# A change to a kernel

A Trainium2 kernel in raw Bass. Each change is traced through the code before it is run; then its result is given, and at the end why.

## The inputs

From the reference program:

~~~python
kernel_name = 'mk_gnn_resnorm_d2_gnn_r8_24be26'
~~~

The reference program's inputs, by name, type and shape:

~~~text
x: float32 [12500, 64]
src: int32 [212500]
dst: int32 [212500]
edge_attr_16: float32 [212500, 16]
L0_gnn_W1: float32 [144, 64]
L0_gnn_b1: float32 [64]
L0_gnn_W2: float32 [144, 64]
L0_gnn_b2: float32 [64]
L0_gnn_W3: float32 [144, 64]
L0_gnn_b3: float32 [64]
L1_gnn_W_edge: float32 [2, 64, 16]
L1_gnn_b_edge: float32 [2, 64]
L1_gnn_W_pre: float32 [2, 64, 192]
L1_gnn_b_pre: float32 [2, 64]
L1_gnn_W_post: float32 [2, 64, 1024]
L1_gnn_b_post: float32 [2, 64]
L1_gnn_W_lin: float32 [2, 64, 64]
L1_gnn_b_lin: float32 [2, 64]
L1_gnn_bn_gamma: float32 [2, 64]
L1_gnn_bn_beta: float32 [2, 64]
~~~

## The kernel

This version passes the check below. Parts that the changes do not touch are left out, as marked.

~~~python
from contextlib import ExitStack
import numpy as np
import concourse.bass as bass
from concourse import mybir
F32 = mybir.dt.float32
I32 = mybir.dt.int32
I16 = mybir.dt.int16
BF16 = mybir.dt.bfloat16
F16 = mybir.dt.float16
ALU = mybir.AluOpType
ACT = mybir.ActivationFunctionType
AX_X = mybir.AxisListType.X
N, E, D, FE = 12500, 212500, 64, 16
P = 128
G = 8
GE = G * P
SLOTS = 4
NG = -(-E // (GE * SLOTS)) * SLOTS
EP = NG * GE
CH = 512
NCH = -(-N // CH)
NP = NCH * CH
assert N + P <= NP
B = CH // P
BLOCKS = -(-N // P)
QUAD = 4
# ... lines 27 to 29 left out
KC = D + 3 * FE + 1
GC = 11
HALF = "PEPEPEP"
TURN = 2 * len(HALF)
POS_P = [p for p in range(TURN) if HALF[p % len(HALF)] == "P"]
POS_E = [p for p in range(TURN) if HALF[p % len(HALF)] == "E"]
NQ = len(POS_E)
KT = 11
HALVES = 2 * KT
NGC = TURN * KT
NE = NQ * KT
GEC = GC * P
COLS = NGC * GC
# ... lines 43 to 45 left out
WIN = 11
HI_A = 46
HI_B = BLOCKS - 2 * HI_A
SUB_B = 6
WX = 4
PARTS = 3 * D
# ... lines 52 to 56 left out
LAYERS = 2
def gate(eng):
    eng.nop(nofuse=True)
class Chip:
# ... lines 61 to 63 left out
    def scope(self, ctx):
# ... lines 65 to 67 left out
        sb = lambda name, shape, dt=F32: ctx.enter_context(nc.sbuf_tensor(name + tag, shape, dt))
        ps = lambda name, shape, dt=F32: ctx.enter_context(nc.psum_tensor(name + tag, shape, dt))
        sems = []
        def sem(name):
            sems.append(nc.alloc_semaphore(name + tag))
            return sems[-1]
# ... lines 74 to 89 left out
class WeightSteps:
# ... lines 91 to 121 left out
        for to, of in self.loads:
            eng.dma_start(to, of).then_inc(self.s_w, 16)
    def tensor(self, pe, ident):
# ... lines 125 to 131 left out
        for n, (k, m, rows) in enumerate(self.parts):
            at = self.wo[:, 6 * k + 2 * m:6 * k + 2 * m + rows // D, :].rearrange("f b c -> f (b c)")
# ... lines 134 to 139 left out
    def scalar(self, nc, act, own):
# ... lines 141 to 150 left out
        for n, (k, m, rows) in enumerate(self.parts):
            to = lambda half: w.post[half, m, k * D:(k + 1) * D]
# ... lines 153 to 166 left out
def prepare(chip, x_pad, src_cols, dst_pad, dst_cols, heads, col_ends, col_heads, firsts, slot_heads, flags, parts,
# ... lines 168 to 172 left out
    with ExitStack() as ctx:
        sb, ps, sem = chip.scope(ctx)
# ... lines 175 to 179 left out
        first = sb("first", [P, NG], I32)
# ... lines 181 to 197 left out
        base = sb("base", [1, NGC], I32)
# ... lines 199 to 204 left out
        rows = sb("rows", [1, 2, NG], I32)
# ... lines 206 to 242 left out
        dense = lambda t: groups(t[:, 0:COLS])[:, :, 1::2, :]
        @block.sync
        def _(sp):
# ... lines 246 to 251 left out
            sp.dma_start(base[:, :], firsts).then_inc(s_small, 16)
# ... lines 253 to 271 left out
            count = 32
# ... lines 273 to 278 left out
            sp.wait_ge(s_kept, count)
# ... lines 280 to 282 left out
        def _(pool):
            iota = lambda out, pattern, base, step: pool.iota(out, pattern, base=base, channel_multiplier=step,
                                                              allow_small_or_imprecise_dtypes=True)
            pool.memset(chip.ident[:, :], 0.0).then_inc(s_zero, 1)
# ... lines 287 to 291 left out
            iota(place[:, :], [[-FE, G]], 0, 1).then_inc(s_place, 1)
            pool.wait_ge(s_zero, 1)
            pool.affine_select(out=chip.ident[:, :], in_=chip.ident[:, :], compare_op=ALU.not_equal,
                               fill=1.0, base=0, pattern=[[-1, P]], channel_multiplier=1).then_inc(s_ident, 1)
# ... lines 296 to 300 left out
        def _(v):
# ... lines 302 to 376 left out
            slots = chip.slots[:, 1:].rearrange("p (h s) -> p h s", s=NQ // 2)
# ... lines 378 to 428 left out
        def _(pe):
# ... lines 430 to 435 left out
        def _(act):
# ... lines 437 to 439 left out
            act.dma_start(first[:, :], heads[0:1, :].broadcast_to([P, NG])).then_inc(s_nxt, 16)
            act.dma_start(nxt[:, :], dst_cols[1][:, 0:NG * G]).then_inc(s_nxt, 16)
            def highest(n):
                act.wait_ge(s_x[n % 2], 16 * (n // 2 + 1))
                nc.scalar.copy(piece(n, 0), xs[:, n % 2]).then_inc(s_high, 1)
            def middle(n):
                act.wait_ge(s_rest, n + 1)
                nc.scalar.copy(piece(n, 1), xs[:, n % 2]).then_inc(s_mid, 1)
# ... lines 448 to 473 left out
        before = load_entry(chip, eng, 1, entry, 0, NG * NP // P)
# ... lines 475 to 480 left out
        before = read(row + 1, 0, NGC * most)
        with eng.Fori(1, turns) as n:
            body(n, eng.snap((before + n).with_bounds(min_val=1, max_val=NGC * most)))
def finished_quads(chip, eng, k, body, ready=None):
# ... lines 485 to 491 left out
class DegreeSteps:
    def __init__(self, sb, sem, acc, rows):
        self.counts, self.rows = acc[KC - 1:KC, :], rows
        self.d = sb("degrees", [P, 8, NP // P])
        self.one = sb("one", [P, 1])
        self.s_cnt, self.s_in, self.s_max, self.s_log, self.s_rows, self.s_out = (
            sem(f"s_deg_{n}") for n in ("cnt", "in", "max", "log", "rows", "out"))
    def view(self, n):
        return self.rows[n].rearrange("(p r) -> p r", p=P)
    def scalar(self, nc, act):
        d = self.d
        act.dma_start(self.rows[0].rearrange("(a n) -> a n", a=1), self.counts).then_inc(self.s_cnt, 16)
# ... lines 504 to 524 left out
def conv_pass(chip, layer, table, src_cols, ea_cols, W, bias, out_rows, degree_rows=None):
    nc = chip.nc
    acc, hs, adj = chip.acc, chip.hs, chip.adj
    first, last = layer == 0, layer == LAYERS
    hots = list(range(TURN)) if first else POS_P
    H = len(hots)
    nth = {pos: n for n, pos in enumerate(hots)}
    M = KC if first else D
    WINDOWS, BASE = (0 if first else 2), 4
# ... lines 534 to 565 stand in the diff
        p_part = ps("p_part", [P, CH])
        p_node = ps("p_node", [P, CH])
        s_idx = [sem(f"s_idx{p}") for p in range(len(POS_P))]
        s_row = [sem(f"s_row{r}") for r in range(SLOTS)]
        s_w = sem("s_w")
        s_pick = sem("s_pick")
# ... lines 572 to 577 stand in the diff
        s_added_x = sem("s_added_x")
        s_near = sem("s_near")
        s_code = sem("s_code")
        s_pair = sem("s_pair")
        s_count = sem("s_count")
        s_adj = sem("s_adj")
        s_adj_end = sem("s_adj_end")
        s_z = sem("s_z")
        s_zs = sem("s_zs")
        s_to_window = sem("s_to_window")
        s_dense = sem("s_dense")
        s_dense_added = sem("s_dense_added")
# ... lines 590 to 594 left out
        s_far_zs = sem("s_far_zs")
# ... lines 596 to 606 left out
        s_nodes = sem("s_nodes")
# ... lines 608 to 611 left out
        degrees = DegreeSteps(sb, sem, acc, degree_rows) if degree_rows is not None else None
        far_turns = lambda eng, k, q, body: repeats(
            eng, chip.eregs, 0, k * NQ + q, body, BLOCKS * P // WX + 1)
        more_windows = lambda eng, k, pos, body: repeats(
            eng, chip.cregs, WINDOWS, k * TURN + (pos + 1), body, NP // P)
        done_with = lambda pos: [q for q, p in enumerate(POS_E) if p + 1 == pos]
        dense_before = lambda pos: sum(p + 1 < pos for p in POS_E)
        @block.sync
        def _(sp):
            def load_ea(k, n):
                sp.dma_start(ea[:, n % 2], ea_cols[:, bass.ds(k * (TURN * GC) + n * GC, GC), :])\
                  .then_inc(s_ea[n % 2], 16)
            def store(n):
# ... lines 625 to 627 left out
                sp.dma_start(out_rows[bass.ds(n * (QUAD * P), QUAD * P), :].rearrange("(c p) f -> p c f", p=P),
                             out[:, bass.ds((n & 1) * QUAD, QUAD), :]).then_inc(s_out, 16)
            if first:
                for n in (0, 1):
                    load_ea(0, n)
            else:
                sp.dma_start(hs[:, :, :], table.rearrange("(c p) f -> p c f", p=P)).then_inc(s_hs, 16)
            with sp.Fori(0, KT) as k:
                for pos in range(TURN):
                    if first:
                        sp.wait_ge(s_ea_step, k * (4 * TURN) + (4 * pos + 4))
# ... lines 639 to 642 left out
                    if pos == TURN - 1:
                        finished_quads(chip, sp, 2 * k, store)
            finished_quads(chip, sp, 2 * KT - 1, store)
            sp.wait_ge(s_out, 32 + 16 * QUADS)
        @block.gpsimd
        def _(pool):
            with pool.Fori(0, KT) as k:
                for p in range(len(POS_P)):
                    pool.wait_ge(s_idx[p], k + 1)
                    if p < SLOTS:
                        pool.wait_ge(s_hot, k * H + (nth[POS_P[p + SLOTS]] + 3))
                    else:
                        pool.wait_ge(s_hot, k * H + (nth[POS_P[p - SLOTS]] + 3 + H))
# ... lines 656 to 683 stand in the diff
                    u = 2 * SLOTS
# ... lines 685 to 702 stand in the diff
                        pe.wait_ge(s_pair, k * EM + (m + 1))
                        pe.wait_ge(s_adj, k * EM + (m + 1))
                        if i == 0:
                            pe.wait_ge(s_adj_end, k * (2 * NQ) + (2 * q + 1))
                        if i == SUB_B:
                            pe.wait_ge(s_adj_end, k * (2 * NQ) + (2 * q + 2))
                        gate(pe)
                        b = i % SUB_B
                        pe.matmul(p_end[:, b * (HI_B * WIN):(b + 1) * (HI_B * WIN)], low_hot[:, q % 2, i, :],
                                  high_hot[:, m % 2, SPLIT:], start=True, stop=True)
                        for a in range(2):
                            mm = pe.matmul(p_count[:, m % 2, a, 0:BANK], low_hot[:, q % 2, i, :],
                                           high_hot[:, m % 2, a * BANK:(a + 1) * BANK], start=True, stop=True)
                        mm.then_inc(s_count, 1)
                    if i == 0:
                        pe.wait_ge(s_adj, k * EM + (q * GC + 2))
                        pe.wait_ge(s_adj_end, k * (2 * NQ) + (2 * q + 1))
                        gate(pe)
# ... lines 721 to 735 stand in the diff
                    for i in range(GC):
                        pe.wait_ge(s_far_pair, x * GC + (i + 1 - GC))
# ... lines 738 to 744 stand in the diff
                    for hi in range(BLOCKS):
                        mm = pe.matmul(p_z[0:WX, 0:PARTS], far_adj[:, hi, :], hs[:, hi, :],
                                       start=(hi == 0), stop=(hi == BLOCKS - 1))
                    mm.then_inc(s_far_z, 1)
# ... lines 749 to 755 stand in the diff
                    gate(pe)
                far_turns(pe, k, q, far_body)
            def convolve(n):
                for b in range(QUAD):
                    for m in range(3):
                        at = hs[:, bass.ds(n * QUAD + b, 1), m * D:(m + 1) * D].rearrange("p a f -> p (a f)")
                        mm = pe.matmul(p_z[0:D, b * P:(b + 1) * P], at, chip.identb[:, :], start=(m == 0), stop=(m == 2))
                mm.then_inc(s_turned, 1)
# ... lines 764 to 766 left out
                for b in range(QUAD):
                    mm = pe.matmul(p_part[:, b * (D + 1):(b + 1) * (D + 1)], sums[:, b * P:(b + 1) * P], wsum[:, :],
                                   start=True, stop=True)
                mm.then_inc(s_sums, 1)
# ... lines 771 to 773 left out
                for b in range(QUAD):
                    mm = pe.matmul(p_node[:, b * D:(b + 1) * D], h_t[:, b * P:(b + 1) * P], wa[:, :], start=True, stop=True)
                mm.then_inc(s_own, 1)
                pe.wait_ge(s_part_s, n + 2)
                gate(pe)
            pe.wait_ge(s_w, 16 * 6)
            pe.wait_ge(s_pick, 1)
            if not first:
                pe.wait_ge(s_hs, 16)
            with pe.Fori(0, KT) as k:
                for pos in range(TURN):
# ... lines 785 to 805 stand in the diff
            finished_quads(chip, pe, 2 * KT - 1, convolve)
        @block.scalar
        def _(act):
            for p, pos in enumerate(POS_P):
                nc.scalar.copy(idx[:, p, :], chip.src[:, pos * GC:(pos + 1) * GC]).then_inc(s_idx[p], 1)
            act.dma_start(wa[:, :], W[0:D, :]).then_inc(s_w, 16)
            act.dma_start(wsum[0:D, 0:D], W[D:2 * D, :]).then_inc(s_w, 16)
            for n in range(3):
                act.dma_start(wsum[D + n * FE:D + (n + 1) * FE, 0:D], W[2 * D:, :]).then_inc(s_w, 16)
            act.dma_start(wsum[KC - 1:KC, 0:D], bias.rearrange("(a f) -> a f", a=1)).then_inc(s_w, 16)
            nc.scalar.copy(wsum[:, D:], chip.ident[0:KC, KC - 1:KC]).then_inc(s_pick, 1)
            if degrees:
                degrees.scalar(nc, act)
            def evacuate(k, q):
                for i in range(GC):
                    m = q * GC + i
                    act.wait_ge(s_count, k * EM + (m + 3))
# ... lines 823 to 837 stand in the diff
                nc.scalar.copy(sums[:, :], acc[0:KC, bass.ds(n * (QUAD * P), QUAD * P)]).then_inc(s_sums_in, 1)
                act.wait_ge(s_turned, n + 1)
                nc.scalar.copy(h_t[:, :], p_z[0:D, 0:QUAD * P]).then_inc(s_h_t, 1)
                act.wait_ge(s_sums, n + 2)
                act.wait_ge(s_conv, n + 1)
                nc.scalar.copy(part_s[:, :, :].rearrange("p b f -> p (b f)"), p_part[:, 0:QUAD * (D + 1)])\
                  .then_inc(s_part_s, 1)
            def half(k, pos):
                h, groups, heavy = (2 * k - 1, k * TURN, k * NQ) if pos is None else (2 * k, k * TURN + 7, k * NQ + NQ // 2)
                added = k * H + 1 if pos is None else k * H + (nth[6] + 2)
                def summed():
                    count = lambda regs, row, entry, most: act.snap((
                        act.value_load(regs[0:1, row, bass.ds(entry, 1)], min_val=1, max_val=most)
                        + act.value_load(regs[0:1, row + 1, bass.ds(entry, 1)], min_val=0, max_val=NGC * most)
                    ).with_bounds(min_val=1, max_val=NGC * most))
                    more = count(chip.cregs, WINDOWS, groups, NP // P)
                    far_more = count(chip.eregs, 0, heavy, BLOCKS * P // WX + 1)
                    act.wait_ge(s_added, added)
                    act.wait_ge(s_added_x, more)
                    act.wait_ge(s_dense_added, heavy + 2)
                    act.wait_ge(s_far_added, far_more)
                finished_quads(chip, act, h, stage, summed)
            with act.Fori(0, KT) as k:
# ... lines 861 to 878 stand in the diff
            far_turns(act, KT, 0, lambda _, x: far_body(0, x))
            half(KT, None)
        @block.vector
        def _(v):
            def place_of(k, n):
                return k * TURN + (hots[n] + 2) if n < H else k * TURN + (TURN + hots[n - H] + 2)
            def build_hot(k, n):
                places = chip.place[:, bass.ds(place_of(k, n), 1), :].rearrange("p a j -> p (a j)")
                return v.tensor_tensor(hot[:, n % 2], chip.ramp16[:, :].unsqueeze(1).broadcast_to([P, GC, P]),
                                       places.unsqueeze(2).broadcast_to([P, GC, P]), ALU.is_equal)
            def build_beyond(n, m):
                for j in range(GC):
                    ins = v.tensor_scalar(hot[:, n % 2, j, :], chip.ramp16[:, :], near[:, j:j + 1],
# ... lines 892 to 899 stand in the diff
                v.wait_ge(s_ea_step, count + 1)
                v.tensor_tensor(ea[:, b], ea[:, b], part(0), ALU.subtract).then_inc(s_ea_step, 1)
                v.wait_ge(s_ea_step, count + 2)
# ... lines 903 to 909 stand in the diff
            def window(base, n, width=P):
                at = v.snap((base + n * width).with_bounds(min_val=0, max_val=NP - P))
                return bass.ds(at, P)
# ... lines 913 to 932 stand in the diff
                m = q * GC + i
                if i == 0:
                    at = bass.ds(k * NQ + (q + 1), 1)
                    gate(v)
                    digits = chip.lo[:, at, :].rearrange("p a j -> p (a j)")
                    v.tensor_copy(code[:, q % 2, :].unsqueeze(1), chip.code[:, at, :]).then_inc(s_code, 1)
                    v.tensor_tensor(low_hot[:, q % 2], chip.ramp16[:, :].unsqueeze(1).broadcast_to([P, GC, P]),
                                    digits.unsqueeze(2).broadcast_to([P, GC, P]), ALU.is_equal)
                    v.wait_ge(s_code, k * NQ + (q + 1))
                v.wait_ge(s_count, k * EM + (m + 1))
                v.tensor_scalar(high_hot[:, m % 2, :], chip.iota16[:, :], code[:, q % 2, i:i + 1], None, ALU.is_equal)\
                 .then_inc(s_pair, 1)
            def evacuate_end(k, q, part):
                i, n = (0, SUB_B) if part == 0 else (SUB_B, GC - SUB_B)
                v.wait_ge(s_count, k * EM + (q * GC + i + n + 2))
                to = adj[:, q % 2, 2 * HI_A:, i * WIN:(i + n) * WIN].rearrange("p h (s w) -> p s h w", w=WIN)
# ... lines 949 to 955 stand in the diff
                to = lambda m: acc[0:D, window(base, m, WX)]
                v.wait_ge(s_dense, k * NQ + (q + 1))
                v.wait_ge(s_added, added)
                v.wait_ge(s_dense_added, k * NQ + (q + 1))
                v.tensor_tensor(to(0), to(0), p_node[0:D, 0:P], ALU.add).then_inc(s_dense_added, 1)
                col = lambda n: far[:, n, :]
                group = k * TURN + (POS_E[q - 1] + 2 if q else POS_E[-1] + 2 - TURN)
                def far_body(m, x):
                    step = lambda n: v.wait_ge(s_far, x * 6 + (n - 6))
                    v.wait_ge(s_dense_added, k * NQ + (q + 2))
                    gate(v)
                    v.tensor_scalar(col(0).unsqueeze(1), chip.place[:, bass.ds(group, 1), :],
                                    chip.shifts[:, bass.ds((m - 1) >> 5, 1)],
                                    chip.near_shifts[:, bass.ds((m - 1) & 31, 1)], ALU.add, ALU.add).then_inc(s_far, 1)
                    v.tensor_scalar(col(1).unsqueeze(1), chip.code[:, bass.ds(k * NQ + q, 1), :], -float(WX),
                                    float(1 - WX), ALU.mult, ALU.add)
                    v.tensor_copy(col(5).unsqueeze(1), chip.lo[:, bass.ds(k * NQ + q, 1), :])
                    step(1)
                    v.tensor_scalar(col(2), col(0), 0.0, None, ALU.is_ge).then_inc(s_far, 1)
                    step(2)
                    v.scalar_tensor_tensor(out=col(2), in0=col(0), scalar=float(WX), in1=col(2),
                                           op0=ALU.is_lt, op1=ALU.mult).then_inc(s_far, 1)
                    v.tensor_tensor(col(3), col(1), col(0), ALU.add).then_inc(s_far, 1)
                    step(4)
                    v.tensor_tensor(col(4), col(3), col(2), ALU.mult).then_inc(s_far, 1)
                    step(5)
                    v.tensor_scalar(col(4), col(4), -1.0, None, ALU.add).then_inc(s_far, 1)
                    step(6)
                    for i in range(GC):
                        if i:
# ... lines 986 to 992 stand in the diff
                    v.wait_ge(s_far_added, x + 1)
                far_turns(v, k, q, far_body)
            def rows(n):
                to = out[:, bass.ds((n & 1) * QUAD, QUAD), :]
                part = lambda m: out[:, bass.ds((n & 1) * QUAD, QUAD), m * D:(m + 1) * D]
                own = p_node[:, 0:QUAD * D].rearrange("p (b f) -> p b f", b=QUAD)
# ... lines 999 to 1001 left out
                v.tensor_tensor(conv[:, :, :], own, part_s[:, :, D:D + 1].broadcast_to([P, QUAD, D]), ALU.mult)\
                 .then_inc(s_step, 1)
                v.wait_ge(s_out, n * 16 + 16)
                if last:
                    v.wait_ge(s_step, n + 1)
                    gate(v)
                    v.tensor_tensor(to, conv[:, :, :], part_s[:, :, 0:D], ALU.add).then_inc(s_conv, 1)
                    v.wait_ge(s_conv, n + 2)
                    v.memset(scratch[:, 0:1], 0.0).then_inc(s_h, 1)
                    return
                v.wait_ge(s_step, n * 4 + 1)
                v.tensor_tensor(conv[:, :, :], conv[:, :, :], part_s[:, :, 0:D], ALU.add).then_inc(s_conv, 1)
                v.wait_ge(s_conv, n + 2)
                gate(v)
                v.tensor_scalar(part(0), conv[:, :, :], 0.0, None, ALU.max).then_inc(s_step, 1)
                v.wait_ge(s_step, n * 4 + 2)
                gate(v)
                v.scalar_tensor_tensor(out=conv[:, :, :], in0=conv[:, :, :], scalar=0.0, in1=part(0),
# ... lines 1020 to 1022 left out
                v.tensor_copy(part(1), conv[:, :, :]).then_inc(s_step, 1)
                v.wait_ge(s_step, n * 4 + 4)
                gate(v)
                v.tensor_tensor(part(2), conv[:, :, :], part(1), ALU.subtract).then_inc(s_h, 1)
            def nodes(h):
                finished_quads(chip, v, h, rows)
                v.memset(scratch[:, 1:2], 0.0).then_inc(s_nodes, 1)
            begun = ((s_hot, H), (s_count, 2), (s_adj, 2), (s_adj_end, 1), (s_dense_added, 1), (s_added_x, 1),
                     (s_far_added, 1), (s_sums, 1), (s_part_s, 1), (s_conv, 1), (s_out, 32), (s_nodes, 1))
# ... lines 1032 to 1043 stand in the diff
            with v.Fori(0, KT) as k:
                for pos in range(TURN):
                    if pos in POS_P:
# ... lines 1047 to 1067 stand in the diff
                                evacuate_end(k, q, 0)
                        evacuate_end(k, q, 1)
            place_slots(KT, 0)
            finish_dense(KT, 0, KT * H + 1)
            nodes(2 * KT - 1)
def pipeline(eng, *stages):
    deep = max(lag for lag, _ in stages)
    start = deep + 2
    pairs = (NCH - start) // 2
    def turn(t):
        for lag, body in stages:
            if 0 <= t - lag < NCH:
                body(t - lag, (t - lag) % 2, (t - lag) // 2)
    for t in range(start):
        turn(t)
# ... lines 1083 to 1087 left out
    for t in range(start + 2 * pairs, NCH + deep):
        turn(t)
# ... lines 1090 to 1097 left out
def spread(row, c, parts):
    return row[bass.ds(c * CH, CH)].rearrange("(a n) -> a n", a=1).broadcast_to([parts, CH])
def final_count(i):
    return 16 * ((NCH + 1 - i) // 2)
def rows_of(t, c):
    return t[bass.ds(c * CH, CH), :].rearrange("(b p) f -> p b f", p=P)
def residual_norm(chip, a, b_rows, out_rows, w=None, q_rows=None, a_rows=None):
# ... lines 1105 to 1107 left out
    with ExitStack() as ctx:
        sb, ps, sem = chip.scope(ctx)
# ... lines 1110 to 1140 left out
        def _(sp):
# ... lines 1142 to 1158 left out
        def _(pool):
            def load(c, i, n):
                reused(pool, s_turn, c)
                gate(pool)
                pool.tensor_copy(x_in[:, i], b[:, bass.ds(c * B, B), :]).then_inc(s_in, 1)
# ... lines 1164 to 1171 left out
        def _(pe):
            def turn(c, i, n):
                pe.wait_ge(s_in, c + 1)
                reused(pe, s_xt, c)
                gate(pe)
                for m in range(B):
                    t = pe.transpose(p_x[:, i, m * P:(m + 1) * P], x_in[:, i, m, :], chip.ident[:, :])
                t.then_inc(s_turn, 1)
# ... lines 1180 to 1190 left out
        def _(act):
# ... lines 1192 to 1201 left out
            def copy_x(c, i, n):
                act.wait_ge(s_turn, c + 1)
                reused(act, s_q, c)
                nc.scalar.copy(x_t[:, i, :], p_x[:, i, :]).then_inc(s_xt, 1)
# ... lines 1206 to 1213 left out
        def _(v):
# ... lines 1215 to 1220 left out
            def center(n):
                v.wait_ge(s_a[n], 16 if a_rows is None else 32)
# ... lines 1223 to 1241 left out
def pna_pass(chip, w, q_rows, src_cols, ea_blocks, flags):
    nc = chip.nc
    acc = chip.acc2
    with ExitStack() as ctx:
        sb, ps, sem = chip.scope(ctx)
        idx = sb("idx", [P, SLOTS, G], I32)
        data = sb("data", [P, SLOTS, G, D])
# ... lines 1249 to 1253 left out
        hot = sb("hot", [P, 2, 2, G, P])
        scratch = sb("scratch", [1, 8])
# ... lines 1256 to 1259 left out
        part = ps("part", [P, 2, 2, P])
# ... lines 1261 to 1274 left out
        s_part = sem("s_part")
        s_added = sem("s_added")
        s_hot_x = sem("s_hot_x")
        s_part_x = sem("s_part_x")
        s_added_x = sem("s_added_x")
# ... lines 1280 to 1288 left out
        def _(sp):
# ... lines 1290 to 1308 left out
        def _(pool):
# ... lines 1310 to 1320 left out
        def _(pe):
# ... lines 1322 to 1345 left out
            def sum_stage(e, slot, turn=None):
                par = slot % 2
                turn_back(e, par)
                pe.wait_ge(s_hot, e + 1)
                pe.wait_ge(s_added, e + 1)
# ... lines 1351 to 1365 left out
            def body(k, r, has_next):
# ... lines 1367 to 1369 left out
                def turn():
                    pe.wait_ge(s_split, i + 1)
                    gate(pe)
                    for j in range(G):
                        m = pe.transpose(p_turn[:, j * P:(j + 1) * P],
                                         t3[:, r, j, 0:2, :].rearrange("p b f -> p (b f)"), chip.ident[:, :])
                    m.then_inc(s_turn, 1)
# ... lines 1377 to 1382 left out
        def _(act):
# ... lines 1384 to 1407 left out
        def _(v):
# ... lines 1409 to 1414 left out
            def add(base, n, x):
                at = v.snap((base + n * P).with_bounds(min_val=0, max_val=NP - P))
                return v.tensor_tensor(acc[:, :, bass.ds(at, P)], acc[:, :, bass.ds(at, P)], part[:, x], ALU.add)
            def finish(e, par):
                base = load_entry(chip, v, 2, e, 0, N)
                v.wait_ge(s_part, e + 1)
                v.wait_ge(s_added, e + 1)
                add(base, 0, 0).then_inc(s_added, 1)
                def more(n, x):
                    v.wait_ge(s_added, e + 2)
                    gate(v)
                    v.tensor_copy(near[:, :].unsqueeze(1), chip.ends[:, bass.ds(e, 1), :]).then_inc(s_near, 1)
                    v.wait_ge(s_near, x)
                    build_beyond(chip, v, hot[:, par], near, n).then_inc(s_hot_x, 1)
                    v.wait_ge(s_part_x, x)
                    add(base, n, 1).then_inc(s_added_x, 1)
                    v.wait_ge(s_added_x, x + 1)
                further_windows(chip, v, e, more)
# ... lines 1433 to 1453 left out
def pna_nodes(chip, w, x_rows, rows):
    nc = chip.nc
    acc = chip.acc2
    low, high = slice(0, D), slice(D, P)
    cnt_row, rden_row, has_row, att_row, amp_row = (rows[n] for n in range(5))
    with ExitStack() as ctx:
        sb, ps, sem = chip.scope(ctx)
# ... lines 1461 to 1487 left out
        def _(sp):
# ... lines 1489 to 1507 left out
        def _(pe):
            def turn(c, i, n):
                pe.wait_ge(s_x[i], n * 16 + 16)
                reused(pe, s["xt"], c)
                gate(pe)
                for b in range(B):
                    t = pe.transpose(p_x[:, i, b * P:(b + 1) * P], xin[:, i, b, :], chip.ident[:, :])
                t.then_inc(s["turn"], 1)
# ... lines 1516 to 1533 left out
        def _(act):
# ... lines 1535 to 1538 left out
            def features(c, i, n):
                act.wait_ge(s["turn"], c + 1)
                reused(act, s["xc"], c)
                reused(act, s["p"], c)
                nc.scalar.copy(xt[0:D, i, :], p_x[:, i, :]).then_inc(s["xt"], 1)
# ... lines 1544 to 1559 left out
        def _(pool):
# ... lines 1561 to 1568 left out
        def _(v):
# ... lines 1570 to 1609 left out
def batch_norm(chip, w, out_rows=None, out_chip=None, next_w=None, q_rows=None):
    nc = chip.nc
    x = chip.acc2[0:D, 0, 0:N]
    HALF = N // 2
    with ExitStack() as ctx:
        sb, ps, sem = chip.scope(ctx)
# ... lines 1616 to 1639 left out
        def _(act):
# ... lines 1641 to 1723 left out
        sb, ps, sem = chip.scope(ctx)
# ... lines 1725 to 1747 left out
def gnn(nc, x_pad, src_cols, dst_pad, dst_cols, heads, col_ends, col_heads, firsts, slot_heads, ea_cols, ea_blocks,
        W1, b1, W2, b2, W3, b3, We, be, Wp, bp, Wo, bo, Wl, bl, bn_g, bn_b, out):
    chip = Chip(nc)
    flags = nc.dram_tensor("flags", [EP], BF16, kind="Internal").ap()
    rows = nc.dram_tensor("node_rows", [5, NP], F32, kind="Internal").ap()
    hs = [nc.dram_tensor(f"h{n}_parts", [HB * P, PARTS], BF16, kind="Internal").ap() for n in range(3)]
# ... lines 1754 to 1759 left out
        sb, ps, sem = chip.scope(ctx)
        chip.ramp = sb("ramp", [P, P])
        chip.shifts = sb("shifts", [P, NP // P])
        chip.ident = sb("ident", [P, P])
        chip.src = sb("src_near", [P, SRC_COLS], I16)
# ... lines 1765 to 1767 left out
            chip.iota16 = sb("iota16", [P, BLOCKS * WIN], F16)
# ... lines 1769 to 1774 left out
            chip.slots = sb("slots", [P, NE + 1])
            chip.cregs = sb("cregs", [1, 5, NGC + 1], I32)
# ... lines 1777 to 1780 left out
            chip.acc = sb("acc", [P, NP])
# ... lines 1782 to 1785 left out
        sb, ps, sem = chip.scope(ctx)
        chip.ends = sb("ends", [P, NG + 1, 2 * G])
        chip.regs = sb("regs", [1, 3, NG + 1], I32)
# ... lines 1789 to 1822 left out
    cols = lambda a: _np.ascontiguousarray(a.reshape(-1, P).T)
# ... lines 1824 to 1850 left out
~~~

## The check

Each version is built for the chip and then run in the instruction-level simulator with its race detector on. The run must end, and the outputs must be finite and agree with the reference within bounds. A version can fail by a data race, a semaphore race, a deadlock, NaN or inf, wrong values, a read of memory that it has not written, or a refusal by the build. The simulator fills memory that was never written with NaN and refuses most reads of bytes that still belong to an earlier tile.

## Change 1, to the kernel above

~~~diff
--- before.py
+++ after.py
@@ -534,32 +534,35 @@
     EM = NQ * GC
     SPLIT = 2 * HI_A * WIN
     BANK = HI_A * WIN
+    EA = 3 * FE + 1
+    WIDE = PARTS + EA + 1 if first else PARTS
     with ExitStack() as ctx:
         sb, ps, sem = chip.scope(ctx)
         idx = sb("idx", [P, len(POS_P), GC], I32)
-        data = sb("data", [P, SLOTS, GC, PARTS], BF16)
+        data = sb("data", [P, SLOTS, GC, WIDE], BF16)
+        by_place = sb("by_place", [P, WIDE])
         hot = sb("hot", [P, 2, GC, P], BF16)
         low_hot = sb("low_hot", [P, 2, GC, P], F16)
         code = sb("code", [P, 2, GC])
         high_hot = sb("high_hot", [P, 2, BLOCKS * WIN], F16)
-        zs = sb("zs", [P, 2, PARTS])
-        to_window = sb("to_window", [P, 2, P])
+        zs = sb("zs", [P, PARTS])
+        to_window = sb("to_window", [P, P])
         sums = sb("sums", [KC, QUAD * P])
         h_t = sb("h_t", [D, QUAD * P])
         part_s = sb("part_s", [P, QUAD, D + 1])
         conv = sb("conv", [P, QUAD, D])
+        far_low = sb("far_low", [P, P], F16)
+        far_high = conv[:, :, :].rearrange("p b f -> p (b f)").bitcast(F16)[:, 0:BLOCKS * WX]
         out = sb("out", [P, 2 * QUAD, D], F32) if last else sb("out", [P, 2 * QUAD, PARTS], BF16)
         wa = sb("wa", [D, D])
         wsum = sb("wsum", [KC, D + 1])
         scratch = sb("scratch", [1, 16])
         far = sb("far", [P, 6, GC])
         near = sb("near", [P, GC])
-        far_low = sb("far_low", [P, P], F16)
-        far_high = sb("far_high", [P, BLOCKS * WX], F16)
         far_adj = sb("far_adj", [P, BLOCKS, WX], BF16)
         if first:
             ea = sb("ea", [P, 2, GC, FE])
-            ea_parts = sb("ea_parts", [P, 2, GC, KC], BF16)
+            dense_ea = sb("dense_ea", [P, GC, EA + 1], BF16)
         p_count = ps("p_count", [P, 2, 2, CH])
         p_end = ps("p_end", [P, CH])
         p_z = ps("p_z", [P, CH])
@@ -572,6 +575,8 @@
         s_hs = sem("s_hs")
         s_hot = sem("s_hot")
         s_part = sem("s_part")
+        s_by_place = sem("s_by_place")
+        s_by_feature = sem("s_by_feature")
         s_added = sem("s_added")
         s_hot_x = sem("s_hot_x")
         s_part_x = sem("s_part_x")
@@ -656,28 +661,54 @@
                     gate(pool)
                     for j in range(GC):
                         pool.indirect_dma_start(
-                            out=data[:, p % SLOTS, j, :], out_offset=None, in_=table[:, :],
+                            out=data[:, p % SLOTS, j, 0:PARTS], out_offset=None, in_=table[:, :],
                             in_offset=bass.IndirectOffsetOnAxis(ap=idx[:, p, j:j + 1], axis=0),
                         ).then_inc(s_row[p % SLOTS], 16)
         @block.tensor
         def _(pe):
+            columns = lambda pos: slice(0, WIDE) if pos in POS_P else slice(PARTS, PARTS + EA)
+            def rows_of_edges(pos, slot, j):
+                return data[:, slot, j, :] if slot is not None else dense_ea[:, j, 0:EA]
             def products(pos, slot):
                 par = nth[pos] % 2
-                def features(j):
-                    for n in range(3):
-                        mm = pe.matmul(p_part[0:D, 0:P], data[:, slot, j, n * D:(n + 1) * D], hot[:, par, j, :],
-                                       start=(not first and j == 0 and n == 0),
-                                       stop=(not first and j == GC - 1 and n == 2))
-                    return mm
-                def attributes(j):
-                    return pe.matmul(p_part[0:KC, 0:P], ea_parts[:, par, j, :], hot[:, par, j, :],
-                                     start=(j == 0), stop=(j == GC - 1))
                 for j in range(GC):
-                    if first and j < GC - 1:
-                        attributes(j)
-                    if slot is not None:
-                        mm = features(j)
-                return attributes(GC - 1) if first else mm
+                    mm = pe.matmul(p_part[:, columns(pos)], hot[:, par, j, :],
+                                   rows_of_edges(pos, slot, j), start=(j == 0), stop=(j == GC - 1))
+                return mm
+            def by_feature(n):
+                to = lambda rows: p_node[0:rows, 2 * P:3 * P]
+                if hots[n] not in POS_P:
+                    return pe.matmul(to(EA), by_place[:, PARTS:PARTS + EA], chip.ident[:, :], start=True, stop=True)
+                if first:
+                    pe.matmul(p_node[D:KC, 2 * P:3 * P], by_place[:, PARTS:PARTS + EA], chip.ident[:, :],
+                              start=True, stop=True)
+                for part in range(3):
+                    mm = pe.matmul(to(D), by_place[:, part * D:(part + 1) * D], chip.ident[:, :],
+                                   start=(part == 0), stop=(part == 2))
+                return mm
+            def further_products(pos, slot):
+                par = nth[pos] % 2
+                to = lambda rows: p_part[0:rows, 0:P]
+                for j in range(GC):
+                    if slot is None:
+                        mm = pe.matmul(to(EA), dense_ea[:, j, 0:EA], hot[:, par, j, :], start=(j == 0), stop=(j == GC - 1))
+                        continue
+                    with_ea = lambda start, stop: pe.matmul(to(M), data[:, slot, j, 2 * D:2 * D + M], hot[:, par, j, :],
+                                                            start=start, stop=stop)
+                    if j < GC - 1:
+                        with_ea(j == 0, False)
+                    for part in range(2):
+                        mm = pe.matmul(to(D), data[:, slot, j, part * D:(part + 1) * D], hot[:, par, j, :],
+                                       start=False, stop=False)
+                return with_ea(False, True) if slot is not None else mm
+            def turn(k, pos):
+                n = nth[pos]
+                pe.wait_ge(s_by_place, k * H + (n + 2))
+                pe.wait_ge(s_added, k * H + (n + 1))
+                pe.wait_ge(s_dense_added, k * NQ + (dense_before(pos + 1) + 1))
+                pe.wait_ge(s_nodes, k * 2 + 1 + (pos >= 4) + (pos >= 11))
+                gate(pe)
+                by_feature(n).then_inc(s_by_feature, 1)
             def by_window(k, pos, slot):
                 n = nth[pos]
                 if slot is not None:
@@ -685,18 +716,19 @@
                     p = POS_P.index(pos)
                     pe.wait_ge(s_row[slot], k * (2 * 16 * GC) + 16 * GC * (p // SLOTS + 1))
                 pe.wait_ge(s_hot, k * H + (H + n + 1))
-                pe.wait_ge(s_added, k * H + (n + 1))
+                pe.wait_ge(s_by_place, k * H + (n + 1))
                 gate(pe)
                 products(pos, slot).then_inc(s_part, 1)
                 def more(_, x):
                     pe.wait_ge(s_hot_x, x)
                     pe.wait_ge(s_added_x, x)
+                    pe.wait_ge(s_by_place, k * H + (n + 2))
                     gate(pe)
-                    products(pos, slot).then_inc(s_part_x, 1)
+                    further_products(pos, slot).then_inc(s_part_x, 1)
                     pe.wait_ge(s_added_x, x + 1)
                     gate(pe)
                 more_windows(pe, k, pos, more)
-            def dense(k, q, count=True):
+            def dense(k, q, count=True, between=None):
                 for i in range(GC):
                     m = q * GC + i
                     if count:
@@ -721,15 +753,18 @@
                     for hi in range(i * BLOCKS // GC, (i + 1) * BLOCKS // GC):
                         mm = pe.matmul(p_z[:, 0:PARTS], adj[:, (q + 1) % 2, hi, :], hs[:, hi, :],
                                        start=(hi == 0), stop=(hi == BLOCKS - 1))
+                    if between and i == 1:
+                        between()
                 mm.then_inc(s_z, 1)
-            def scatter(k, q, nodes, counted):
+            def scatter(k, q, nodes, added, counted):
                 pe.wait_ge(s_zs, k * NQ + (q + 1))
                 pe.wait_ge(s_to_window, k * NQ + (q + 1))
                 pe.wait_ge(s_dense_added, k * NQ + (q + 1))
                 pe.wait_ge(s_nodes, k * 2 + nodes)
+                pe.wait_ge(s_added, added)
                 gate(pe)
                 for n in range(3):
-                    mm = pe.matmul(p_node[0:D, 0:P], zs[:, q % 2, n * D:(n + 1) * D], to_window[:, q % 2, :],
+                    mm = pe.matmul(p_node[0:D, 0:P], zs[:, n * D:(n + 1) * D], to_window[:, :],
                                    start=(n == 0), stop=(n == 2))
                 mm.then_inc(s_dense, 1)
                 def far_body(_, x):
@@ -738,7 +773,7 @@
                         if i == 0:
                             pe.wait_ge(s_adj, k * EM + (q * GC + counted + 2))
                         gate(pe)
-                        pe.matmul(p_count[:, 0, 0, 0:BLOCKS * WX], far_low[:, :], far_high[:, :],
+                        pe.matmul(p_count[:, 0, 0, 0:BLOCKS * WX], far_low[:, :], far_high,
                                   start=(i == 0), stop=(i == GC - 1)).then_inc(s_far_count, 1)
                     pe.wait_ge(s_far_adj, x)
                     gate(pe)
@@ -749,7 +784,7 @@
                     pe.wait_ge(s_far_zs, x)
                     gate(pe)
                     for n in range(3):
-                        mm = pe.matmul(p_node[0:D, 0:P], zs[0:WX, q % 2, n * D:(n + 1) * D], chip.ident[0:WX, :],
+                        mm = pe.matmul(p_node[0:D, 0:P], zs[0:WX, n * D:(n + 1) * D], chip.ident[0:WX, :],
                                        start=(n == 0), stop=(n == 2))
                     mm.then_inc(s_far_dense, 1)
                     pe.wait_ge(s_far_added, x + 1)
@@ -785,21 +820,24 @@
                     if pos in POS_P:
                         by_window(k, pos, POS_P.index(pos) % SLOTS)
                         for q in done_with(pos):
-                            scatter(k, q, 1 + (pos > 4) + (pos > 11), GC)
+                            scatter(k, q, 1 + (pos > 4) + (pos > 11), k * H + (nth[pos] + 1), GC)
                         def banks_read():
-                            pe.wait_ge(s_added, k * H + (nth[pos] + 2))
+                            pe.wait_ge(s_by_place, k * H + (nth[pos] + 2))
                             pe.wait_ge(s_dense_added, k * NQ + (POS_E.index(pos - 1) + 2))
                             gate(pe)
                         if pos == 4:
                             finished_quads(chip, pe, 2 * k - 1, convolve, banks_read)
                         if pos == 11:
                             finished_quads(chip, pe, 2 * k, convolve, banks_read)
+                        if pos + 1 not in POS_E:
+                            turn(k, pos)
                     else:
+                        turn(k, pos - 1)
                         if first:
                             by_window(k, pos, None)
-                        dense(k, POS_E.index(pos))
+                        dense(k, POS_E.index(pos), between=(lambda pos=pos: turn(k, pos)) if first else None)
             dense(KT, 0, count=False)
-            scatter(KT, 0, 1, 0)
+            scatter(KT, 0, 1, KT * H + 1, 0)
             pe.wait_ge(s_added, KT * H + 1)
             pe.wait_ge(s_dense_added, KT * NQ + 2)
             gate(pe)
@@ -823,15 +861,23 @@
                     to = adj[:, q % 2, 0:2 * HI_A, i * WIN:(i + 1) * WIN].rearrange("p (a h) w -> p a h w", a=2)
                     nc.scalar.copy(to, p_count[:, m % 2, :, 0:BANK].rearrange("p a (h w) -> p a h w", w=WIN))\
                       .then_inc(s_adj, 1)
+            def copy_places(k, pos):
+                n = nth[pos]
+                act.wait_ge(s_part, k * H + (n + 1))
+                act.wait_ge(s_by_feature, k * H + (n + 1))
+                gate(act)
+                cols = slice(0, WIDE) if pos in POS_P else slice(PARTS, PARTS + EA)
+                nc.scalar.copy(by_place[:, cols], p_part[:, cols])\
+                  .then_inc(s_by_place, 1)
             def copy_z(k, q):
                 act.wait_ge(s_z, k * NQ + (q + 1))
-                nc.scalar.copy(zs[:, q % 2, :], p_z[:, 0:PARTS]).then_inc(s_zs, 1)
+                nc.scalar.copy(zs[:, :], p_z[:, 0:PARTS]).then_inc(s_zs, 1)
             def far_body(q, x):
                 act.wait_ge(s_far_count, x * GC)
                 nc.scalar.copy(far_adj[:, :, :], p_count[:, 0, 0, 0:BLOCKS * WX].rearrange("p (h w) -> p h w", w=WX))\
                   .then_inc(s_far_adj, 1)
                 act.wait_ge(s_far_z, x)
-                nc.scalar.copy(zs[0:WX, q % 2, :], p_z[0:WX, 0:PARTS]).then_inc(s_far_zs, 1)
+                nc.scalar.copy(zs[0:WX, :], p_z[0:WX, 0:PARTS]).then_inc(s_far_zs, 1)
             def stage(n):
                 act.wait_ge(s_sums, n + 1)
                 gate(act)
@@ -861,18 +907,21 @@
                 for pos in range(TURN):
                     if pos in POS_P:
                         p = POS_P.index(pos)
-                        for q in done_with(pos):
-                            far_turns(act, k, q, lambda _, x, q=q: far_body(q, x))
                         act.wait_ge(s_row[p % SLOTS], k * (2 * 16 * GC) + 16 * GC * (p // SLOTS + 1))
                         gate(act)
                         nc.scalar.copy(idx[:, p, :], chip.src[:, bass.ds(k * (TURN * GC) + (TURN + pos) * GC, GC)])\
                           .then_inc(s_idx[p], 1)
+                        copy_places(k, pos)
+                        for q in done_with(pos):
+                            far_turns(act, k, q, lambda _, x, q=q: far_body(q, x))
                         if pos == 4:
                             half(k, None)
                         if pos == 11:
                             half(k, pos)
                     else:
                         q = POS_E.index(pos)
+                        if first:
+                            copy_places(k, pos)
                         evacuate(k, q)
                         copy_z(k, q)
             copy_z(KT, 0)
@@ -892,8 +941,9 @@
                                           chip.shifts[:, bass.ds(m, 1)], ALU.subtract, ALU.is_equal)
                 return ins
             def split_ea(k, n):
-                b = n % 2
-                part = lambda m: ea_parts[:, b, :, D + m * FE:D + (m + 1) * FE]
+                b, pos = n % 2, hots[n % H]
+                to = data[:, POS_P.index(pos) % SLOTS, :, PARTS:] if pos in POS_P else dense_ea
+                part = lambda m: to[:, :, m * FE:(m + 1) * FE]
                 count = k * (4 * TURN) + 4 * n
                 v.wait_ge(s_ea[b], k * (16 * TURN // 2) + 16 * (n // 2 + 1))
                 v.tensor_copy(part(0), ea[:, b]).then_inc(s_ea_step, 1)
@@ -903,7 +953,9 @@
                 v.tensor_copy(part(1), ea[:, b]).then_inc(s_ea_step, 1)
                 v.wait_ge(s_ea_step, count + 3)
                 v.tensor_tensor(part(2), ea[:, b], part(1), ALU.subtract).then_inc(s_ea_step, 1)
-            def prepare_hot(k, n):
+            def prepare_hot(k, n, begun=True):
+                if begun:
+                    v.wait_ge(s_part, k * H + (n - 1))
                 if first:
                     split_ea(k, n)
                 build_hot(k, n).then_inc(s_hot, 1)
@@ -913,20 +965,28 @@
             def finish(k, pos):
                 n = nth[pos]
                 base = v.value_load(chip.cregs[0:1, BASE, bass.ds(k * TURN + (pos + 1), 1)], min_val=0, max_val=N)
-                to = lambda m: acc[0:M, window(base, m)]
-                v.wait_ge(s_part, k * H + (n + 1))
+                rows, at = (slice(0, M), M) if pos in POS_P else (slice(D, KC), EA)
+                to = acc[rows, window(base, 0)]
+                v.wait_ge(s_by_feature, k * H + (n + 2))
                 v.wait_ge(s_added, k * H + (n + 1))
-                v.wait_ge(s_dense_added, k * NQ + (dense_before(pos) + 1))
-                v.tensor_tensor(to(0), to(0), p_part[0:M, 0:P], ALU.add).then_inc(s_added, 1)
+                v.wait_ge(s_dense_added, k * NQ + (dense_before(pos + 1) + 1))
+                v.tensor_tensor(to, to, p_node[0:at, 2 * P:3 * P], ALU.add).then_inc(s_added, 1)
+            def finish_further(k, pos):
+                n = nth[pos]
+                rows, at = (slice(0, M), M) if pos in POS_P else (slice(D, KC), EA)
                 def more(m, x):
-                    v.wait_ge(s_added, k * H + (n + 2))
+                    base = v.value_load(chip.cregs[0:1, BASE, bass.ds(k * TURN + (pos + 1), 1)], min_val=0, max_val=N)
+                    to = acc[rows, window(base, m)]
+                    v.wait_ge(s_part, k * H + (n + 1))
                     gate(v)
                     v.tensor_copy(near[:, :].unsqueeze(1), chip.place[:, bass.ds(place_of(k, n), 1), :])\
                      .then_inc(s_near, 1)
                     v.wait_ge(s_near, x)
                     build_beyond(n, m).then_inc(s_hot_x, 1)
                     v.wait_ge(s_part_x, x)
-                    v.tensor_tensor(to(m), to(m), p_part[0:M, 0:P], ALU.add).then_inc(s_added_x, 1)
+                    v.wait_ge(s_added, k * H + (n + 1))
+                    v.wait_ge(s_dense_added, k * NQ + (dense_before(pos) + 1))
+                    v.tensor_tensor(to, to, p_part[0:at, 0:P], ALU.add).then_inc(s_added_x, 1)
                     v.wait_ge(s_added_x, x + 1)
                 more_windows(v, k, pos, more)
             def pair(k, q, i):
@@ -949,7 +1009,7 @@
                 v.tensor_copy(to, p_end[:, 0:n * HI_B * WIN].rearrange("p (s h w) -> p s h w", s=n, w=WIN))\
                  .then_inc(s_adj_end, 1)
             def place_slots(k, q):
-                v.tensor_scalar(to_window[:, q % 2, :], chip.ramp[:, :], chip.slots[:, bass.ds(k * NQ + q, 1)], None,
+                v.tensor_scalar(to_window[:, :], chip.ramp[:, :], chip.slots[:, bass.ds(k * NQ + q, 1)], None,
                                 ALU.is_equal).then_inc(s_to_window, 1)
             def finish_dense(k, q, added):
                 base = v.value_load(chip.eregs[0:1, 2, bass.ds(k * NQ + q, 1)], min_val=0, max_val=N)
@@ -986,7 +1046,7 @@
                             v.wait_ge(s_far_count, x * GC + (i - GC))
                         v.tensor_scalar(far_low[:, :], chip.ramp16[:, :], far[:, 5, i:i + 1], None,
                                         ALU.is_equal)
-                        v.tensor_scalar(far_high[:, :], chip.iota16[:, 0:BLOCKS * WX], far[:, 4, i:i + 1], None,
+                        v.tensor_scalar(far_high, chip.iota16[:, 0:BLOCKS * WX], far[:, 4, i:i + 1], None,
                                         ALU.is_equal).then_inc(s_far_pair, 1)
                     v.wait_ge(s_far_dense, x)
                     v.tensor_tensor(to(m - 1), to(m - 1), p_node[0:D, 0:P], ALU.add).then_inc(s_far_added, 1)
@@ -1032,12 +1092,14 @@
             for n, (s, count) in enumerate(begun):
                 v.memset(scratch[:, n + 2:n + 3], 0.0).then_inc(s, count)
             if first:
-                v.memset(ea_parts[:, :, :, 0:D], 0.0)
-                v.memset(ea_parts[:, :, :, KC - 1:], 1.0)
+                v.memset(data[:, :, :, WIDE - 2:], 1.0)
+                v.memset(dense_ea[:, :, EA - 1:EA], 1.0)
                 v.memset(adj[:, 1], 0.0)
                 v.memset(adj[:, 0, :, GC * WIN:], 0.0)
+            v.memset(scratch[:, 0:1], 0.0).then_inc(s_by_feature, 1)
+            v.memset(by_place[:, :], 0.0).then_inc(s_by_place, 1)
             for n in (0, 1):
-                prepare_hot(0, n)
+                prepare_hot(0, n, False)
             v.memset(acc[0:M, :], 0.0).then_inc(s_added, 1)
             if degrees:
                 degrees.vector(v)
@@ -1047,21 +1109,26 @@
                         if pos + 1 in POS_E:
                             for i in (0, 1):
                                 pair(k, POS_E.index(pos + 1), i)
-                        finish(k, pos)
+                        finish_further(k, pos)
                         prepare_hot(k, nth[pos] + 2)
                         for q in done_with(pos):
-                            finish_dense(k, q, k * H + (nth[pos] + 2))
+                            finish_dense(k, q, k * H + (nth[pos] + 1))
                         if pos == 4:
                             nodes(2 * k - 1)
                         if pos == 11:
                             nodes(2 * k)
+                        if pos + 1 not in POS_E:
+                            finish(k, pos)
                     else:
                         q = POS_E.index(pos)
+                        finish(k, pos - 1)
                         if first:
-                            finish(k, pos)
+                            finish_further(k, pos)
                             prepare_hot(k, nth[pos] + 2)
                         for i in range(2, GC):
                             pair(k, q, i)
+                            if first and i == 3:
+                                finish(k, pos)
                             if i == 3:
                                 place_slots(k, q)
                             if i == SUB_B:
~~~

### Trace

1. Hunks in order.
 - Allocation: `WIDE` = 242 (first) or 192. `data` widens; `by_place` is new; `zs` and `to_window` become single; `far_high` becomes an F16 view of `conv`; `ea_parts` becomes `dense_ea`.
 - Semaphores `s_by_place` and `s_by_feature` are added.
 - Pool: the gather writes `0:PARTS` only.
 - PE: `products` is turned around (places on PSUM rows); `by_feature`, `further_products` and `turn` are added. `by_window` waits on `s_by_place`. `dense` gains `between`, `scatter` gains `added`.
 - ACT: `copy_places` is added; `far_turns` moves after it.
 - DVE: attributes are split into `data`/`dense_ea`; `prepare_hot` waits on `s_part`; `finish` is split in two; memsets and loop order change.

2. Space and shapes. In the first layer `data` gains 4·11·50·2 = 4400 B, `by_place` 968 and `dense_ea` 1100. Gone are 4972 (`ea_parts`), 768, 512 and 784, so the sum falls by 568 B. Other layers shrink too. `far_high` needs 98·4 = 392 F16 and `conv` holds 1024 B = 512 F16. PSUM stays at eight banks. `p_part[:, 0:242]` is 968 B, inside one bank.

3. Are all bytes of `data` written before `products` reads them? Columns 0:192 come from the gather and 192:240 from `part(0..2)`. Columns 240 and 241 come from `v.memset(data[:, :, :, WIDE - 2:], 1.0)`. In `dense_ea`, 0:48 come from the split and 48 from the memset; column 49 is never read, because reads stop at `0:EA`. These precede the `s_hot` increment on the DVE. `by_place` is fully zeroed.

4. Mathematics. `products` gives [place, feature]. `by_feature` multiplies by the identity and returns [feature, place]. For P, rows 64..112 get the 49 attributes and rows 0..63 the sum of three parts; `acc[0:113]` adds `p_node[0:113, 256:384]`. For E, rows 0..48 are added to `acc[64:113]`; only one of those inputs is in SBUF, so the two-SBUF-input quadrant rule does not apply. Output partition 64 is a legal column tile position by the Trainium skill's TensorE page.
 `further_products`: `2*D:2*D+113` = 128..240 is part 2 plus attributes. j=0 starts on all 113 rows, parts 0 and 1 add to rows 0..63, and j=10 ends with `with_ea(False, True)`. Each j contributes once per part.

5. Does sharing the `p_node` bank break accumulation? The Trainium skill's PSUM page says a start clears bits for the bank and quadrants, not data. `by_feature`'s groups are consecutive on PE, as are those of `scatter`, so no open group is cleared. The finished columns 256:384 keep their data.

6. P-bank protocol on `p_part`. `products(n)` waits `s_by_place` ≥ kH+n+1; with the initial 1 that is copy n-1. For n=0, k=0 it is 1, from the memset. `more` waits kH+n+2, so the copy of the first window precedes the overwrite; the DVE add is awaited through `s_added_x` x+1. The convolution waits `s_by_place` for the current pos, and `s_part_s` closes ACT's read afterwards. No two engines meet there.

7. `by_place` itself: `copy_places(n)` waits `s_by_feature` ≥ kH+n+1, which is the initial 1 plus n transposes, so `by_feature(n-1)` has read it. `turn(n)` waits kH+n+2 on `s_by_place`, so copy n is in.

8. P-bank protocol on `p_node`. The DVE read in `finish(n)` must end before any PE write.
 - `turn(n+1)` waits `s_added` ≥ kH+n+2, which is `finish(n)`.
 - At pos 2, `scatter` waits kH+3, which is `finish(1)`.
 - At pos 4 and 11 the convolution follows a `scatter` with that wait.
 - `turn(4)` waits `s_nodes` 2k+2, and `nodes(2k-1)` delivers that before the DVE reaches `finish(4)`.
 - `turn(11)` needs 2k+3, met by `nodes(2k)`.
 - The dense read is covered by `dense_before(pos+1)+1`. Pos 2: 2, from `finish_dense(0)`; pos 6: 4, from q=2; pos 13: 7, from q=5. Far reads end with `s_far_added`.
 - At the end, `scatter(KT, 0, 1, KT*H+1, 0)` waits for `finish(13)` of the last turn.

9. Deadlock, first layer, k=0, pos 0 and 1. PE runs products(0), and ACT copies (`s_by_place` 2). DVE pairs 0 and 1, prepares n=2 after `s_part` ≥ 1, then in pos 1 waits `s_by_feature` ≥ 2. PE `turn(0)` needs `s_by_place` 2, `s_added` 1, `s_dense_added` 1, `s_nodes` 1: all there. PE then runs products(1); ACT copies it before `evacuate`. Dense i=0 and 1 need pairs 0 and 1, already made, and `s_adj` 1 and 2, begun with 2. `between` runs `turn(1)`: `s_by_place` 3, `s_added` 2 from `finish(0)`. DVE pairs 2 and 3 need `s_count` 3 and 4, delivered by dense i=0 and 1 before `between`. `finish(1)` at i==3 then finds `s_by_feature` 3. No cycle.

10. Further windows and far turns. At pos 2 the ACT order is idx, `copy_places(2)`, then far. PE's `more` needs that copy; PE's far part comes later and needs ACT's far part. Copy 2 needs `turn(1)`, already past. With far first this could have closed a ring; the moved lines prevent it. DVE's further add waits `s_added` kH+n+1, its own earlier `finish(n-1)`.

11. Middle, k≥1 with neighbours 6 and 7: `turn(6)` and `finish(6)` close pos 6 and pos 7 follows. ACT at 11 waits `s_added` ≥ kH+8 = `finish(6)`. At pos 4 it needs kH+1, `finish(13)` of the previous turn. Neither waits on a delayed `finish` of its own position. Last layer: H=8 and `turn` runs at the start of E or at the end of 6 and 13; the counts use `nth`, so n goes 0..7 the same way.

12. Reuse of `hot`, `data` and `dense_ea`: `prepare_hot(n)` waits `s_part` ≥ kH+n-1, product n-2, and follows `finish_further(n-2)`. Slot 0 at n=7 was last read at pos 0. `dense_ea` at n=3 was last read at pos 1, exactly product n-2. Pool's release for p=0 needs `build_hot(k-1, 9)`, which now waits for product 7. DMA columns and split columns are disjoint.

13. Single `zs`: `copy_z(q)` waits `s_z`, whose matmul follows `scatter(q-1)` and its far loop on PE, and matmuls finish in order. Single `to_window`: `place_slots(q+1)` follows `finish_dense(q)`, which waited `s_dense`. `conv` as `far_high`: every far turn ends on `s_far_added`, after PE's reads, before `nodes` writes `conv`; the next far turn follows `scatter`, which waited `s_nodes`.

14. Can different increments meet a wait? DVE adds the first 1 to both new semaphores. ACT's first `s_by_place` increment needs `s_part` 1, which needed `s_by_place` 1. PE's first `s_by_feature` increment needs `s_by_place` 2. The order is forced.

15. Accumulator order: `finish_dense` now asks kH+nth+1 because `finish(pos)` comes after it; `finish` asks `dense_before(pos+1)+1`. Both wait on the previous writer of `acc`, and further adds are awaited at their own loop end.

16. The riskiest new access is `by_feature` into the `p_node` bank that the DVE reads; `pe.wait_ge(s_added, k * H + (n + 1))` in `turn` and `pe.wait_ge(s_added, added)` in `scatter` close it together with the `s_dense_added`, `s_nodes` and `s_far_added` waits of step 8. Residual doubt lies in the builder's handling of the `bitcast` view and of the output at partition 64. Nothing printed fails, so the forecast is a pass.

Verdict before the run: it passes the check (chance of passing: 82 in 100).

### Result

The version passed the check. It also gave the right result on a Trainium2 chip.

## Why change 1 passed

A near version failed with a data race:

~~~text
PsumBankConflict: PSUM bank conflict (core 0): Activation READ(p_part_6) and the earlier PE WRITE(p_part_6) both use PSUM bank 6, partitions 0-31, and nothing orders them: the earlier instruction is PE instruction #58 and engine Activation is only synchronized with PE instructions through #47.
Prior Instruction I-1314 :  PE Matmult out=[dt.float32@p_part_6_set+448:[[512, 128], [1, 49]]] in=[dt.bfloat16@dense_ea_6_set+500:[[550, 128], [1, 49]], dt.bfloat16@hot_6_set+2688:[[2816, 128], [1, 128]]] start_tensor_calc=False stop_tensor_calc=True tile_size=(128, 128) tile_position=(0, 0)  update:S[s_part_6]++1
[cut]
~~~

From that version to this one (the hunks that bear on the fault; 12 others are left out):

~~~diff
--- before.py
+++ after.py
@@ -673,5 +673,5 @@
                 par = nth[pos] % 2
                 for j in range(GC):
-                    mm = pe.matmul(p_part[:, par * (CH // 2):par * (CH // 2) + CH // 2][:, columns(pos)], hot[:, par, j, :],
+                    mm = pe.matmul(p_part[:, columns(pos)], hot[:, par, j, :],
                                    rows_of_edges(pos, slot, j), start=(j == 0), stop=(j == GC - 1))
                 return mm
@@ -859,5 +868,5 @@
                 gate(act)
                 cols = slice(0, WIDE) if pos in POS_P else slice(PARTS, PARTS + EA)
-                nc.scalar.copy(by_place[:, cols], p_part[:, (n % 2) * (CH // 2):(n % 2 + 1) * (CH // 2)][:, cols])\
+                nc.scalar.copy(by_place[:, cols], p_part[:, cols])\
                   .then_inc(s_by_place, 1)
             def copy_z(k, q):
@@ -1088,5 +1097,6 @@
                 v.memset(adj[:, 1], 0.0)
                 v.memset(adj[:, 0, :, GC * WIN:], 0.0)
-            v.memset(by_place[:, :], 0.0).then_inc(s_by_place, 2)
+            v.memset(scratch[:, 0:1], 0.0).then_inc(s_by_feature, 1)
+            v.memset(by_place[:, :], 0.0).then_inc(s_by_place, 1)
             for n in (0, 1):
                 prepare_hot(0, n, False)
~~~

The near version broke on the `p_part` bank. PE fills it with the first-window product of each position in `hots`, and ACT drains that product with `nc.scalar.copy(by_place[:, cols], p_part[:, cols])`. The guard is `pe.wait_ge(s_by_place, k * H + (n + 1))`. With the memset giving `s_by_place` 1, product n starts only after copy n-1.

The near version gave 2 in that memset, so under the same wait product n needed only copy n-2. It alternated halves of `p_part`, `par * (CH // 2)`, but both halves lie in one 2 KiB bank. The message's PE write lands at 448 = 256 + 192, with `hot` at 2688 = 1408 + 1280 and `dense_ea` at 500 = 10·50. That is the last (j = 10) matmul of an odd product at a dense position. The gap from #47 to #58 is 11, equal to `GC`, so ACT was likely unsynchronized with that product's 11 matmuls. The ACT read is not printed; likely it is `copy_places` of the preceding position, on the other half.

The rule comes from the message, and the Trainium skill's PSUM page agrees: engines must be ordered by bank and quadrant, and disjoint columns of one bank still collide. With one column range and an initial count of 1, each product waits for the copy before it through `s_by_place`, and each copy waits for its own product through `s_part`.

The trace in hindsight. The forecast was right. Step 6 decided it: "with the initial 1 that is copy n-1" is exactly the count that the near version lacked. Step 8 does the same for `p_node`, though step 16 ranks that bank as the riskiest, while the near run broke on `p_part`. The convolution part of step 6 leans on `finished_quads`, whose body is left out; its callback `banks_read` and most of `convolve` are printed. The pass settles step 16's open doubts, the `bitcast` view and the output at partition 64: the build accepted both, and the chip run gave the right result.

To carry over. When two engines pass PSUM results through column halves of one bank, check that the starting semaphore count orders each write after the previous read of the whole bank, because disjoint columns in the same quadrant still collide.
